# Move the reciprocal-square-root refinement of the layer norm from GpSimd to the Vector engine, as products taken by `tensor_reduce`

A Trainium2 kernel in raw Bass, reviewed for correctness before it was run.

## The reference

~~~python
import numpy as np
import jax
import jax.numpy as jnp
def _softmax(x, axis=-1):
    return jax.nn.softmax(x, axis=axis)
def _gelu(x):
    return jax.nn.gelu(x, approximate=True)
def _silu(x):
    return jax.nn.silu(x)
def _sigmoid(x):
    return jax.nn.sigmoid(x)
def _layernorm(x, axis=-1, eps=1e-05):
    m = jnp.mean(x, axis=axis, keepdims=True)
    v = jnp.var(x, axis=axis, keepdims=True)
    return (x - m) / jnp.sqrt(v + eps)
def _scatter_add(tgt, idx, src, axis=0):
    return tgt.at[idx].add(src)
def _segment_sum(src, seg, n):
    return jax.ops.segment_sum(src, seg, n)
kernel_name = 'mk_gnn_resnorm_d1_gnn_r32_82b123'
def setup_inputs(seed: int=0):
    np.random.seed(seed)
    _w = jnp.asarray
    def _rec_inputs():
        import jax
        import jax.numpy as jnp
        _gk = jax.random.key(seed)
        x = -1.686e-05 + 1 * jax.random.normal(jax.random.fold_in(_gk, 1), (50000, 160), jnp.float32)
        src = jax.random.randint(jax.random.fold_in(_gk, 2), (50000,), 0, 50000, jnp.int32)
        dst = jnp.minimum((50000 * jax.random.uniform(jax.random.fold_in(_gk, 3), (50000,)) ** 2.0).astype(jnp.int32), 49999)
        _o = jnp.argsort(dst, stable=True)
        src = src[_o]
        dst = dst[_o]
        edge_attr_4 = -0.000107899 + 1.00008 * jax.random.normal(jax.random.fold_in(_gk, 12), (50000, 4), jnp.float32)
        edge_attr_8 = 0.000398945 + 1.00003 * jax.random.normal(jax.random.fold_in(_gk, 13), (50000, 8), jnp.float32)
        node_vec1 = jax.random.uniform(jax.random.fold_in(_gk, 14), (50000, 1), jnp.float32, 0.0, 1)
        return (x, src, dst, edge_attr_4, edge_attr_8, node_vec1)
    x, src, dst, edge_attr_4, edge_attr_8, node_vec1 = _rec_inputs()
    def _L0_gnn_setup():
        import jax, jax.numpy as jnp
        import numpy as np
        INV3 = 1.0 / np.sqrt(3.0)
        def _fctp(x_s, x_v, attr, w0, w1):
            s = x_s @ w0 * (1.0 / np.sqrt(x_s.shape[-1])) * attr
            v = jnp.einsum('nud,uw->nwd', x_v, w1) * (1.0 / np.sqrt(x_v.shape[-2])) * attr[..., None]
            return (s, v)
        key = jax.random.key(seed)
        ks = jax.random.split(key, 16)
        N, E = (50000, 25000)
        inp = {'node_input': jax.random.normal(ks[0], (N, 160), jnp.float32), 'node_attr': jnp.ones((N, 1), jnp.float32), 'edge_attr': jax.random.normal(ks[1], (E, 4), jnp.float32), 'edge_scalars': jax.random.normal(ks[2], (E, 8), jnp.float32), 'sc_w0': jax.random.normal(ks[3], (64, 64), jnp.float32), 'sc_w1': jax.random.normal(ks[4], (32, 32), jnp.float32), 'lin1_w0': jax.random.normal(ks[5], (64, 64), jnp.float32), 'lin1_w1': jax.random.normal(ks[6], (32, 32), jnp.float32), 'fc_w1': jax.random.normal(ks[7], (8, 64), jnp.float32), 'fc_w2': jax.random.normal(ks[8], (64, 192), jnp.float32), 'lin2_w0': jax.random.normal(ks[9], (96, 64), jnp.float32), 'lin2_w1': jax.random.normal(ks[10], (96, 32), jnp.float32), 'lin3_w': jax.random.normal(ks[11], (96, 1), jnp.float32), 'edge_src': jax.random.randint(ks[12], (E,), 0, N), 'edge_dst': jax.random.randint(ks[13], (E,), 0, N), 'num_neighbors': 16}
        return inp
    _L0_gnn_all = _L0_gnn_setup()
    _L0_gnn_in = {k: v for k, v in _L0_gnn_all.items() if k in ('sc_w0', 'sc_w1', 'lin1_w0', 'lin1_w1', 'fc_w1', 'fc_w2', 'lin2_w0', 'lin2_w1', 'lin3_w')}
    del _L0_gnn_all
    return {'x': x, 'src': src, 'dst': dst, 'edge_attr_4': edge_attr_4, 'edge_attr_8': edge_attr_8, 'node_vec1': node_vec1, 'L0_gnn_sc_w0': _L0_gnn_in['sc_w0'], 'L0_gnn_sc_w1': _L0_gnn_in['sc_w1'], 'L0_gnn_lin1_w0': _L0_gnn_in['lin1_w0'], 'L0_gnn_lin1_w1': _L0_gnn_in['lin1_w1'], 'L0_gnn_fc_w1': _L0_gnn_in['fc_w1'], 'L0_gnn_fc_w2': _L0_gnn_in['fc_w2'], 'L0_gnn_lin2_w0': _L0_gnn_in['lin2_w0'], 'L0_gnn_lin2_w1': _L0_gnn_in['lin2_w1'], 'L0_gnn_lin3_w': _L0_gnn_in['lin3_w']}
def reference(x, src, dst, edge_attr_4, edge_attr_8, node_vec1, L0_gnn_sc_w0, L0_gnn_sc_w1, L0_gnn_lin1_w0, L0_gnn_lin1_w1, L0_gnn_fc_w1, L0_gnn_fc_w2, L0_gnn_lin2_w0, L0_gnn_lin2_w1, L0_gnn_lin3_w):
    import jax
    import jax.numpy as jnp
    def _L0_gnn_ref(node_input, node_attr, edge_attr, edge_scalars, sc_w0, sc_w1, lin1_w0, lin1_w1, fc_w1, fc_w2, lin2_w0, lin2_w1, lin3_w, edge_src, edge_dst, num_neighbors):
        import jax, jax.numpy as jnp
        import numpy as np
        INV3 = 1.0 / np.sqrt(3.0)
        def _fctp(x_s, x_v, attr, w0, w1):
            s = x_s @ w0 * (1.0 / np.sqrt(x_s.shape[-1])) * attr
            v = jnp.einsum('nud,uw->nwd', x_v, w1) * (1.0 / np.sqrt(x_v.shape[-2])) * attr[..., None]
            return (s, v)
        N = node_input.shape[0]
        h = jax.nn.silu(edge_scalars @ fc_w1 * (1.0 / np.sqrt(8.0)))
        weight = h @ fc_w2 * (1.0 / np.sqrt(64.0))
        xs, xv = (node_input[:, :64], node_input[:, 64:].reshape(N, 32, 3))
        sc_s, sc_v = _fctp(xs, xv, node_attr, sc_w0, sc_w1)
        f_s, f_v = _fctp(xs, xv, node_attr, lin1_w0, lin1_w1)
        gs = f_s[edge_src]
        gv = f_v[edge_src]
        ys, yv = (edge_attr[:, :1], edge_attr[:, 1:])
        w1_, w2_ = (weight[:, :64], weight[:, 64:128])
        w3_, w4_ = (weight[:, 128:160], weight[:, 160:192])
        m0a = gs * ys * w1_
        m0b = jnp.sum(gv * yv[:, None, :], -1) * INV3 * w4_
        m1a = gs[..., None] * yv[:, None, :] * w2_[..., None]
        m1b = gv * ys[..., None] * w3_[..., None]
        E = m0a.shape[0]
        edge_feat = jnp.concatenate([m0a, m0b, m1a.reshape(E, 192), m1b.reshape(E, 96)], -1)
        mid = jax.ops.segment_sum(edge_feat, edge_dst, num_segments=N)
        mid = mid / np.sqrt(float(num_neighbors))
        mid_s, mid_v = (mid[:, :96], mid[:, 96:].reshape(N, 96, 3))
        c_s, c_v = _fctp(mid_s, mid_v, node_attr, lin2_w0, lin2_w1)
        conv = jnp.concatenate([c_s, c_v.reshape(N, -1)], -1)
        scfeat = jnp.concatenate([sc_s, sc_v.reshape(N, -1)], -1)
        angle = 0.1 * (mid_s @ lin3_w) * (1.0 / np.sqrt(96.0)) * node_attr
        return jnp.cos(angle) * scfeat + jnp.sin(angle) * conv
    x = _layernorm(x + _L0_gnn_ref(x, node_vec1, edge_attr_4, edge_attr_8, L0_gnn_sc_w0, L0_gnn_sc_w1, L0_gnn_lin1_w0, L0_gnn_lin1_w1, L0_gnn_fc_w1, L0_gnn_fc_w2, L0_gnn_lin2_w0, L0_gnn_lin2_w1, L0_gnn_lin3_w, src, dst, 16), axis=-1)
    return x
_drawn_inputs = setup_inputs
def setup_inputs(seed=0):
    import zlib
    import numpy as np
    out = dict(_drawn_inputs(seed))
    spreads = {}
    factors = {'edge_attr_4': 8.0,
     'edge_attr_8': 8.0,
     'L0_gnn_lin1_w0': 8.0,
     'L0_gnn_lin1_w1': 8.0,
     'L0_gnn_fc_w1': 8.0,
     'L0_gnn_fc_w2': 8.0,
     'L0_gnn_lin2_w0': 8.0,
     'L0_gnn_lin2_w1': 8.0,
     'L0_gnn_lin3_w': 8.0}
    for name, (base, spread) in spreads.items():
        noise = np.random.default_rng([zlib.crc32(name.encode()), seed]).standard_normal(out[name].shape)
        drawn = base * np.exp(spread * noise) if base else spread * noise
        out[name] = jnp.asarray(drawn.astype(out[name].dtype))
    for name, factor in factors.items():
        out[name] = (out[name] * factor).astype(out[name].dtype)
    return out
~~~

## The kernel before

This version passed the check below.

Parts that the change does not touch are left out, as marked.

~~~python
import concourse.bass as bass
from concourse import mybir
from contextlib import ExitStack
import math
import numpy as np
P = 128
NS, NV, MU = 64, 96, 32
ROW = NS + NV
ROWA = ROW + 1
NW = 2 * NS + 2 * MU
EDGE_S = 8
OUTW = ROWA + MU
G = 4
SPARE = 8
RING = 48
X_RING = 48
GATHER_SEMS = 16
AHEAD = 60
TAIL = 8
SLOTS = 4
CHUNK = 4
ROUNDS = 2
ZEROING = 3
BATCH = 7
LOADED = 3
STAGED = 4
Y_RING = 18
EPS = 1e-5
NEIGHBORS = 16.0
CONSTANTS = {
    "ident": (P, P), "weight": (P, 2 * P), "fc_w1": (2 * EDGE_S, 2 * NS), "fc_w2": (P, NW), "lin1_a": (P, ROW),
    "lin1_b": (NS, 2 * NS), "lin2_a": (P, NS + 1 + MU), "lin2_b": (P, OUTW), "sc_a": (P, ROW), "sc_b": (P, 2 * NS),
}
def batches_of(groups, first, last):
    sizes = first + [BATCH] * ((groups - sum(first) - sum(last)) // BATCH) + last
    starts = [sum(sizes[:b]) for b in range(len(sizes))]
    return list(zip(starts, sizes))
def wait(eng, sem, count):
    if count > 0:
        eng.wait_ge(sem, count)
def gnn_program(nc, xa, x_odd, x_last, src, dst, dst_rows, ea4, ea8t, constants, acc, out):
    fp32, i32 = mybir.dt.float32, mybir.dt.int32
    ALU, ACT = mybir.AluOpType, mybir.ActivationFunctionType
    NT = dst.shape[1]
    NPAIR = NT // 2
    NG = NT // G
    NODES = NT * P
    BATCHES = batches_of(NG, [2, BATCH - 2], [])
    NB = len(BATCHES)
    LOAD_OF = [(b, i) for b, (_, count) in enumerate(BATCHES) for i in range(count)]
    STATS = batches_of(NG, [], [4, BATCH - 4])
    NK = len(STATS)
    STAT_OF = [(k, i) for k, (_, count) in enumerate(STATS) for i in range(count)]
    REFINE = 10
    TAIL_FIRST, TAIL_MIDDLE = STATS[NK - 3][0], STATS[NK - 2][0]
    def after(k):
        g, count = STATS[k]
        return g + count
    def batch_rows(t, b):
        g, count = BATCHES[b]
        return t[g * G * P:(g + count) * G * P, :].rearrange("(p j) c -> p j c", p=P)
    ZEROS = acc.shape[0] // (SPARE * P)
    acc_z = acc.rearrange("(c p k) r -> c p (k r)", p=P, k=SPARE)
    with ExitStack() as ctx:
        def sb(name, shape, dt=fp32):
            return ctx.enter_context(nc.sbuf_tensor(name, shape, dt))
        def ps(name):
            return ctx.enter_context(nc.psum_tensor(name, [P, 512], fp32))
        def sem(name):
            return ctx.enter_context(nc.semaphore(name))
# ... lines 71 to 77 left out
        dst_f = sb("dst_f", [P, NT])
        spare_row = sb("spare_row", [P, NT], i32)
        to_spare = sb("to_spare", [P, NT])
        ea4_sb = sb("ea4_sb", [P, NT, 4])
        src_sb = sb("src_sb", [P, NT], i32)
        row_sb = sb("row_sb", [P, NT], i32)
        dst_i = row_sb
        is_last = sb("is_last", [P, NT])
        dstrow_sb = sb("dstrow_sb", [P, ROUNDS, 2 * CHUNK + 1, P], i32)
        CS_COLUMNS = LOADED * BATCH * G * ROWA
        shared = sb("shared", [P, CS_COLUMNS + Y_RING * G * ROW])
        cs_sb = shared[:, 0:CS_COLUMNS].rearrange("p (b j c) -> p b j c", b=LOADED, c=ROWA)
        y_sb = shared[:, CS_COLUMNS:CS_COLUMNS + Y_RING * G * ROW].rearrange("p (s j c) -> p s j c", s=Y_RING, c=ROW)
        at = 0
        def edge(columns):
            nonlocal at
            at += columns
            return shared[:, at - columns:at]
        comb_sb = edge(RING * 2 * ROWA).rearrange("p (s j c) -> p s j c", s=RING, j=2)
        feat_sb = edge(SLOTS * 2 * OUTW).rearrange("p (s j c) -> p s j c", s=SLOTS, j=2)
        xt_sb = edge(2 * 3 * P).rearrange("p (s c) -> p s c", s=2)
        h_sb = edge(2 * P).rearrange("p (s c) -> p s c", s=2)
        f_sb = edge(2 * 2 * ROW).rearrange("p (s j c) -> p s j c", s=2, j=2)
        q_sb = edge(SLOTS * 2 * 4).rearrange("p (s j c) -> p s j c", s=SLOTS, j=2)
        tm_sb = edge(2 * 3 * MU).rearrange("p (j d c) -> p j d c", j=2, d=3)
# ... lines 103 to 112 left out
        XN_COLUMNS = LOADED * BATCH * G * ROWA
        x_shared = sb("x_shared", [P, XN_COLUMNS + LOADED * BATCH * G * (ROW - P)])
        xn_sb = x_shared[:, 0:XN_COLUMNS].rearrange("p (b j c) -> p b j c", b=LOADED, c=ROWA)
        xl_sb = x_shared[:, XN_COLUMNS:].rearrange("p (b c) -> p b c", b=LOADED)
        x_sb = x_shared[:, 0:X_RING * 2 * ROWA].rearrange("p (s c) -> p s c", s=X_RING)
        xnt_zeros = sb("xnt_zeros", [P, max(SPARE * ROWA, 2 * (G + 1) * P)])
        xnt_sb = xnt_zeros[:, 0:2 * (G + 1) * P].rearrange("p (s c) -> p s c", s=2)
        zeros = xnt_zeros[:, 0:SPARE * ROWA]
        NJ = BATCH * G
        angles = sb("angles", [P, 3, NJ])
        turns = sb("turns", [P, BATCH, G + 1])
        reduced = sb("reduced", [P, BATCH, G + 1])
        red = sb("red", [P, 2, NJ])
        redabs = sb("redabs", [P, NJ])
        trig = sb("trig", [P, 2, 2, NJ])
        trig_a = sb("trig_a", [P, 2, 2, NJ])
        stats = sb("stats", [P, 2, NJ, 9])
        mdiff = sb("mdiff", [P, NJ])
        mdiff2 = sb("mdiff2", [P, BATCH, G + 1])
        msum = sb("msum", [P, BATCH, G + 1])
        var = sb("var", [P, 2, NJ])
        guess = sb("guess", [P, 2, NJ])
        fix = sb("fix", [P, NJ])
        fix2 = sb("fix2", [P, NJ])
        root = sb("root", [P, NJ])
        rstd_mean = sb("rstd_mean", [P, STAGED, 2, NJ])
        shift = sb("shift", [P, STAGED, NJ])
        XTZ, FPT, OC, W = (ctx.enter_context(nc.psum_tensor(n, [P, 2, 512], fp32)) for n in ("XTZ", "FPT", "OC", "W"))
        XT, Z, F, PT, OUT, COMB = XTZ[:, 0, :], XTZ[:, 1, :], FPT[:, 0, :], FPT[:, 1, :], OC[:, 0, :], OC[:, 1, :]
        xnt_banks = (XTZ, FPT)
        sc_banks = (W, OC)
        consts = sem("consts")
        idx_in = sem("idx_in")
        zeroed_tile = sem("zeroed_tile")
        acc_zeroed = [sem(f"acc_zeroed{s}") for s in range(ZEROING)]
        prep = sem("prep")
        weights_scaled = sem("weights_scaled")
        gathered = [sem(f"gathered{s}") for s in range(GATHER_SEMS)]
        src_in = sem("src_in")
        e8_in = [sem(f"e8_in{s}") for s in range(ROUNDS)]
# ... lines 153 to 155 left out
        prodt_ready, out_ready, comb_ready = sem("prodt_ready"), sem("out_ready"), sem("comb_ready")
        h_done, xt_copied, f_copied, pt_copied = sem("h_done"), sem("xt_copied"), sem("f_copied"), sem("pt_copied")
        out_copied, comb_copied = sem("out_copied"), sem("comb_copied")
        q_done, prod_done, feat_done = sem("q_done"), sem("prod_done"), sem("feat_done")
        same_done, row_done = sem("same_done"), sem("row_done")
        tm_done, ts_done, vq_done, cnt_done, spare_done = (sem(n) for n in ("tm_done", "ts_done", "vq_done", "cnt_done", "spare_done"))
        last_done = sem("last_done")
        xn_in = [sem(f"xn_in{s}") for s in range(LOADED)]
        xl_in = [sem(f"xl_in{s}") for s in range(LOADED)]
        acc_in = [sem(f"acc_in{s}") for s in range(LOADED)]
        stored = [sem(f"stored{s}") for s in range(Y_RING)]
        xnt_ready, xnt_copied, sc_ready = sem("xnt_ready"), sem("xnt_copied"), sem("sc_ready")
        multiplied, angled, red_done, abs_done, trig_done, triga_done = (
            sem(n) for n in ("multiplied", "angled", "red_done", "abs_done", "trig_done", "triga_done"))
        times_sine, x_added, y_done, stats_done = sem("times_sine"), sem("x_added"), sem("y_done"), sem("stats_done")
        moments, guess_done, refined, mean_done, shift_done = (
            sem(n) for n in ("moments", "guess_done", "refined", "mean_done", "shift_done"))
        norm_done, norm_pool, norm_dve = sem("norm_done"), sem("norm_pool"), sem("norm_dve")
        chain = sem("chain")
        block = ctx.enter_context(nc.Block())
        @block.sync
        def _(sp):
            sp.dma_start(src_sb[:, :], src).then_inc(src_in, 16)
            sp.dma_start(constants_sb[:, :], constants).then_inc(consts, 16)
            sp.wait_ge(zeroed_tile, 1)
            for c in range(ZEROS):
                wait(sp, acc_zeroed[c % ZEROING], c // ZEROING * 16)
                sp.dma_start(acc_z[c, :, :], zeros[:, :]).then_inc(acc_zeroed[c % ZEROING], 16)
            for z in range(ZEROING):
                sp.wait_ge(acc_zeroed[z], 16 * len(range(z, ZEROS, ZEROING)))
            def load_x(b):
                g, count = BATCHES[b]
# ... lines 188 to 201 left out
            def store(s):
                b = max(k for k in range(NB) if BATCHES[k][0] <= s)
                g, count = BATCHES[b]
                sp.wait_ge(norm_done, s + 1)
                if s >= TAIL_FIRST:
                    sp.wait_ge(norm_dve, s + 1 - TAIL_FIRST)
# ... lines 208 to 220 left out
            for b in range(LOADED, NB):
                load_x(b)
                load_acc(b)
                g, count = BATCHES[b - 1]
                while stores < g - BATCH - 5:
                    store(stores)
                    stores += 1
# ... lines 228 to 233 left out
        def _(pool):
            pool.memset(zeros[:, :], 0.0).then_inc(zeroed_tile, 1)
            pool.memset(half_pi[:, :], math.pi / 2).then_inc(prep, 1)
            pool.iota(spare_row[:, :], pattern=[[0, NPAIR], [P, 2]], base=NODES, channel_multiplier=1).then_inc(prep, 1)
            def gather(n):
# ... lines 239 to 246 left out
                pool.indirect_dma_start(
                    out=x_sb[:, slot, j * ROWA:(j + 1) * ROWA], out_offset=None, in_=(xa, x_odd)[j],
                    in_offset=bass.IndirectOffsetOnAxis(ap=src_sb[:, n:n + 1], axis=0),
                ).then_inc(gathered[sem_at], 16)
            def scatter(t):
# ... lines 252 to 257 left out
                pool.indirect_dma_start(
                    out=acc, out_offset=bass.IndirectOffsetOnAxis(ap=row_sb[:, t:t + 1], axis=0),
                    in_=comb_sb[:, k % RING, j, :], in_offset=None, compute_op=ALU.add,
                ).then_inc(scattered[j], 16)
            pool.wait_ge(src_in, 16)
# ... lines 263 to 272 left out
            def multiply_angle(b):
# ... lines 274 to 277 left out
                if b:
                    pool.wait_ge(red_done, b)
                pool.tensor_tensor(out=angles[:, 0, 0:n], in0=cs_sb[:, slot, 0:n, ROW], in1=xn_sb[:, slot, 0:n, 0],
                                   op=ALU.mult).then_inc(multiplied, 1)
            def scale_trig(b):
                n = BATCHES[b][1] * G
                pool.wait_ge(trig_done, b + 1)
                if b >= 2:
                    over, groups = BATCHES[b - 2]
                    pool.wait_ge(y_done, over + groups)
                    pool.wait_ge(times_sine, over + groups)
                attr = xn_sb[:, b % LOADED, 0:n, 0]
                for h in range(2):
                    last = pool.tensor_tensor(out=trig_a[:, b % 2, h, 0:n], in0=trig[:, b % 2, h, 0:n], in1=attr, op=ALU.mult)
                last.then_inc(triga_done, 1)
            def root_of(k):
                n, at = STATS[k][1] * G, k * REFINE
                v, w, t, u, y = var[:, k % 2, 0:n], guess[:, k % 2, 0:n], fix[:, 0:n], fix2[:, 0:n], root[:, 0:n]
                c = math.sqrt(ROW)
                pool.wait_ge(guess_done, k + 1)
                if k >= STAGED:
                    pool.wait_ge(norm_done, after(k - STAGED))
                    pool.wait_ge(shift_done, k - STAGED + 1)
                if k:
                    pool.wait_ge(refined, at)
                pool.tensor_tensor(out=t, in0=w, in1=w, op=ALU.mult).then_inc(refined, 1)
                yield
                pool.wait_ge(refined, at + 1)
                pool.tensor_tensor(out=t, in0=t, in1=v, op=ALU.mult).then_inc(refined, 1)
                yield
                pool.wait_ge(refined, at + 2)
                pool.tensor_scalar(u, t, 0.375, -1.25, ALU.mult, ALU.add).then_inc(refined, 1)
                yield
                pool.wait_ge(refined, at + 3)
                pool.tensor_tensor(out=t, in0=t, in1=u, op=ALU.mult).then_inc(refined, 1)
                yield
                pool.wait_ge(refined, at + 4)
                pool.tensor_scalar(u, t, 1.0, 1.875, ALU.mult, ALU.add).then_inc(refined, 1)
                yield
                pool.wait_ge(refined, at + 5)
                pool.tensor_tensor(out=y, in0=w, in1=u, op=ALU.mult).then_inc(refined, 1)
                yield
                pool.wait_ge(refined, at + 6)
                pool.tensor_tensor(out=t, in0=y, in1=y, op=ALU.mult).then_inc(refined, 1)
                yield
                pool.wait_ge(refined, at + 7)
                pool.tensor_tensor(out=t, in0=t, in1=v, op=ALU.mult).then_inc(refined, 1)
                yield
                pool.wait_ge(refined, at + 8)
                pool.tensor_scalar(u, t, -0.5 * c, 1.5 * c, ALU.mult, ALU.add).then_inc(refined, 1)
                yield
                pool.wait_ge(refined, at + 9)
                pool.tensor_tensor(out=rstd_mean[:, k % STAGED, 0, 0:n], in0=y, in1=u, op=ALU.mult).then_inc(refined, 1)
                yield
            def conv_times_sine(g):
                b, i = LOAD_OF[g]
                rows = slice(i * G, (i + 1) * G)
                if i == 0:
                    pool.wait_ge(triga_done, b + 1)
                cs = cs_sb[:, b % LOADED, rows, 0:ROW]
                sine = trig_a[:, b % 2, 1, rows].rearrange("p (g o) -> p g o", o=1).to_broadcast([P, G, ROW])
                pool.tensor_tensor(out=cs, in0=cs, in1=sine, op=ALU.mult).then_inc(times_sine, 1)
            def add_x(g):
                b, i = LOAD_OF[g]
                rows = slice(i * G, (i + 1) * G)
                cs = cs_sb[:, b % LOADED, rows, 0:ROW]
                pool.wait_ge(times_sine, g + 1)
                pool.tensor_tensor(out=cs, in0=cs, in1=xn_sb[:, b % LOADED, rows, 1:ROWA], op=ALU.add).then_inc(x_added, 1)
            def normalize_tail(g):
                k, i = STAT_OF[g]
                pool.wait_ge(shift_done, k + 1)
                n, y = i * G + 3, y_sb[:, g % Y_RING, 3, :]
                pool.tensor_scalar(y, y, rstd_mean[:, k % STAGED, 0, n:n + 1], shift[:, k % STAGED, n:n + 1],
                                   ALU.mult, ALU.add).then_inc(norm_pool, 1)
            for b in range(2):
                multiply_angle(b)
                scale_trig(b)
            conv_times_sine(0)
            behind = iter(())
            for g in range(NG):
                b, i = LOAD_OF[g]
                count = BATCHES[b][1]
                for k in range(NK - 1):
                    if g == after(k) + 2:
                        behind = root_of(k)
                if i == min(5, count - 1) and b >= 1 and b + 1 < NB:
                    scale_trig(b + 1)
                if g + 1 < NG:
                    conv_times_sine(g + 1)
                next(behind, None)
                next(behind, None)
                add_x(g)
                if i == 2 and b + 1 < NB:
                    multiply_angle(b + 1)
                next(behind, None)
                next(behind, None)
            for _ in behind:
                pass
            for g in range(TAIL_FIRST, TAIL_MIDDLE):
                normalize_tail(g)
            for _ in root_of(NK - 1):
                pass
        @block.tensor
        def _(pe):
            pe.wait_ge(consts, 16)
            pe.wait_ge(weights_scaled, 1)
            def combine(t):
                e, j = t // 2, t % 2
                if j == 0:
                    pe.wait_ge(feat_done, e + 1)
                    pe.wait_ge(same_done, e + 1)
                wait(pe, comb_copied, t)
                out_rows = COMB[:, j * ROWA:(j + 1) * ROWA]
                last = nc.tensor.matmul(out_rows, same_sb[:, e % SLOTS, j, 0:P], feat_sb[:, e % SLOTS, j, 0:ROWA],
                                        start=True, stop=t == 0)
                if t > 0:
                    b, i = (t - 1) // 2, (t - 1) % 2
# ... lines 395 to 397 left out
            for k in range(-1, NPAIR + 4):
# ... lines 399 to 421 left out
                if 0 <= k < NPAIR:
                    pe.wait_ge(xt_copied, k + 1)
                    wait(pe, f_copied, k)
                    for j in range(2):
                        nc.tensor.matmul(F[:, j * ROW:(j + 1) * ROW], xt_sb[:, k % 2, j * P:(j + 1) * P],
                                         lin1_a_sb[:, :], start=j == 0, stop=False)
                    last = nc.tensor.matmul(F[:, 0:2 * ROW].rearrange("p (j c) -> p j c", j=2)[:, :, 0:NS],
                                            xt_sb[0:NS, k % 2, 2 * P:3 * P],
                                            lin1_b_sb[:, :].rearrange("p (j c) -> p j c", j=2), start=False, stop=True)
# ... lines 431 to 437 left out
                if a < NPAIR:
# ... lines 439 to 444 left out
                    wait(pe, xt_copied, a)
                    for b, column in enumerate((1, ROWA + ROW - P, 1 + P)):
                        last = nc.tensor.transpose(XT[:, b * P:(b + 1) * P], x_sb[:, a % X_RING, column:column + P],
                                                   ident_sb[:, :])
# ... lines 449 to 463 left out
            def self_connection(g):
# ... lines 465 to 468 left out
                for h in range(2):
                    for j in range(2):
                        nc.tensor.matmul(banks[:, h, j * ROW:(j + 1) * ROW], xnt[:, (2 * h + j) * P:(2 * h + j + 1) * P],
                                         sc_a_sb[:, :], start=j == 0, stop=False)
                for h in range(2):
                    r = h * NS
                    last = nc.tensor.matmul(banks[:, h, 0:2 * ROW].rearrange("p (j c) -> p j c", j=2)[:, :, NV:ROW],
                                            xnt[r:r + NS, G * P:(G + 1) * P],
                                            sc_b_sb[r:r + NS, :].rearrange("p (j c) -> p j c", j=2),
# ... lines 478 to 487 left out
        def _(act):
# ... lines 489 to 508 left out
            CHUNKS = NPAIR // CHUNK
# ... lines 510 to 560 left out
            def normalize(s):
                k, i = STAT_OF[s]
                act.wait_ge(shift_done, k + 1)
                y = y_sb[:, s % Y_RING, :, :]
                for j in range(G if s < TAIL_FIRST else 2):
                    n = i * G + j
                    last = nc.scalar.activation(y[:, j, :], y[:, j, :], ACT.Identity, bias=shift[:, k % STAGED, n:n + 1],
                                                scale=rstd_mean[:, k % STAGED, 0, n:n + 1])
                last.then_inc(norm_done, 1)
            copy_transposed(0)
            for b in range(2):
# ... lines 572 to 589 left out
        def _(dve):
# ... lines 591 to 593 left out
            for w, s in ((fc_w2_sb, s64), (lin1_a_sb[0:NV, :], s32), (lin1_a_sb[NV:P, :], s64), (lin1_b_sb, s64), (sc_a_sb[0:NV, :], s32), (sc_a_sb[NV:P, :], s64), (sc_b_sb, s64),
                         (lin2_a_sb, s96), (lin2_b_sb, s96)):
                last = nc.vector.tensor_scalar(w[:, :], w[:, :], s, None, ALU.mult)
            last.then_inc(chain, 1)
            dve.wait_ge(chain, 1)
            nc.vector.tensor_scalar(lin2_a_sb[0:NS, NS:NS + 1], lin2_a_sb[0:NS, NS:NS + 1], 0.1, None, ALU.mult)
            nc.vector.tensor_scalar(lin2_b_sb[NV:P, :], lin2_b_sb[NV:P, :], 1.0 / math.sqrt(3.0), None,
                                    ALU.mult).then_inc(chain, 1)
            dve.wait_ge(chain, 2)
            nc.vector.tensor_scalar(lin2_b_sb[NV:P, ROW:ROWA], lin2_b_sb[NV:P, ROW:ROWA], 0.1, None,
                                    ALU.mult).then_inc(weights_scaled, 1)
            dve.wait_ge(idx_in, 32)
# ... lines 606 to 610 left out
            for k in range(NPAIR + 3):
                d = k - 3
                if d >= 0:
                    o = feat_sb[:, d % SLOTS, :, :]
                    dve.wait_ge(out_copied, d + 1)
                    nc.vector.tensor_tensor(
                        vq_sb[:, :, :, :],
                        o[:, :, ROWA:OUTW].rearrange("p j (c o) -> p j c o", o=1).to_broadcast([P, 2, MU, 3]),
                        q_sb[:, d % SLOTS, :, 1:4].rearrange("p j (o c) -> p j o c", o=1).to_broadcast([P, 2, MU, 3]),
                        ALU.mult).then_inc(vq_done, 1)
                    chunk = d // CHUNK
# ... lines 622 to 624 left out
                    for j in range(2):
                        r = d % CHUNK * 2 + j
                        last = nc.vector.tensor_scalar(same_sb[:, d % SLOTS, j, :].rearrange("p (b e) -> p b e", b=2),
                                                       dstrow_sb[:, chunk % ROUNDS, r:r + 2, :],
                                                       dst_f[:, 2 * d + j:2 * d + j + 1], None, ALU.is_equal)
                    last.then_inc(same_done, 1)
                    dve.wait_ge(vq_done, d + 1)
                    nc.vector.tensor_tensor(o[:, :, 0:NV], o[:, :, 0:NV],
                                            vq_sb[:, :, :, :].rearrange("p j c o -> p j (c o)"),
                                            ALU.add).then_inc(feat_done, 1)
                    dve.wait_ge(same_done, d + 1)
                    for j in range(2):
                        last = nc.vector.tensor_tensor_reduce(
                            out=junk_sb[:, j, :], in0=same_sb[:, d % SLOTS, j, :], in1=weight_sb[:, :], scale=1.0,
                            scalar=0.0, op0=ALU.mult, op1=ALU.add, accum_out=later_cnt[:, d % 2, j:j + 1])
                    last.then_inc(cnt_done, 1)
                if k < NPAIR:
                    dve.wait_ge(gathered[k % GATHER_SEMS], (k // GATHER_SEMS + 1) * 32)
                    nc.vector.tensor_tensor(q_sb[:, k % SLOTS, :, :], ea4_sb[:, 2 * k:2 * k + 2, :],
                                            x_sb[:, k % X_RING, 0:2 * ROWA:2 * ROWA - 1].rearrange(
                                                "p (j o) -> p j o", o=1).to_broadcast([P, 2, 4]),
                                            ALU.mult).then_inc(q_done, 1)
                if d >= 0:
                    dve.wait_ge(cnt_done, d + 1)
                    nc.vector.scalar_tensor_tensor(shift_sb[:, d % 2, :], later_cnt[:, d % 2, :], 0.0,
                                                   to_spare[:, 2 * d:2 * d + 2], ALU.is_gt, ALU.mult
                                                   ).then_inc(spare_done, 1)
                    nc.vector.tensor_scalar(is_last[:, 2 * d:2 * d + 2], later_cnt[:, d % 2, :], 1.0, None,
                                            ALU.is_lt).then_inc(last_done, 1)
                if k < NPAIR:
# ... lines 655 to 657 left out
                    dve.wait_ge(f_copied, k + 1)
                    nc.vector.tensor_tensor(tm_sb[:, :, :, :], f[:, :, NS:ROW].rearrange("p j (d c) -> p j d c", d=3),
                                            q[:, :, 1:4].rearrange("p j (d o) -> p j d o", o=1).to_broadcast([P, 2, 3, MU]),
                                            ALU.mult).then_inc(tm_done, 1)
                if d >= 0:
                    dve.wait_ge(spare_done, d + 1)
                    nc.vector.tensor_tensor(row_sb[:, 2 * d:2 * d + 2], shift_sb[:, d % 2, :],
                                            dst_f[:, 2 * d:2 * d + 2], ALU.add).then_inc(row_done, 1)
                if k < NPAIR:
                    dve.wait_ge(w_ready, k + 1)
# ... lines 668 to 672 left out
                    nc.vector.tensor_reduce(ts_sb[:, :, :], tm_sb[:, :, :, :].rearrange("p j d c -> p j c d"),
                                            mybir.AxisListType.X, ALU.add).then_inc(ts_done, 1)
                    for j in range(2):
                        nc.vector.scalar_tensor_tensor(
                            pb_sb[:, k % 2, j, 0:NV].rearrange("p (d c) -> p d c", d=3),
                            f[:, j, NS:ROW].rearrange("p (d c) -> p d c", d=3), q[:, j, 0:1],
                            w[:, j, 2 * NS:2 * NS + MU].rearrange("p (o c) -> p o c", o=1).to_broadcast([P, 3, MU]),
                            ALU.mult, ALU.mult)
                    nc.vector.tensor_tensor(pa_sb[:, k % 2, :, NS:P], f[:, :, 0:NS], w[:, :, NS:2 * NS], ALU.mult)
                    dve.wait_ge(ts_done, k + 1)
                    nc.vector.tensor_tensor(pb_sb[:, k % 2, :, NV:P], ts_sb[:, :, :], w[:, :, 2 * NS + MU:NW],
                                            ALU.mult).then_inc(prod_done, 1)
            C1 = 6.28125
            C2 = 2.0 * math.pi - C1
            MAGIC = 1.5 * 2.0 ** 23
            PI = 3.1415925
            ANGLE_LINKS, MOMENT_LINKS = 4, 5
            X = mybir.AxisListType.X
            def by_group(t, count):
                return t[:, 0:count * G].rearrange("p (i j) -> p i j", j=G)
            def angle(b):
                count = BATCHES[b][1]
                n, at = count * G, b * ANGLE_LINKS
                tu, rd = turns[:, 0:count, 0:G], reduced[:, 0:count, 0:G]
                dve.wait_ge(multiplied, b + 1)
                nc.vector.tensor_scalar(tu, by_group(angles[:, 0, :], count), 1.0 / (2.0 * math.pi), MAGIC,
                                        ALU.mult, ALU.add).then_inc(angled, 1)
                yield
                dve.wait_ge(angled, at + 1)
                nc.vector.tensor_scalar(by_group(angles[:, 1, :], count), tu, -MAGIC, -C1, ALU.add, ALU.mult).then_inc(angled, 1)
                yield
                nc.vector.tensor_scalar(by_group(angles[:, 2, :], count), tu, -MAGIC, -C2, ALU.add, ALU.mult).then_inc(angled, 1)
                yield
                dve.wait_ge(angled, at + 3)
                nc.vector.tensor_reduce(rd, angles[:, :, 0:n].rearrange("p k (i j) -> p i j k", j=G), X, ALU.add
                                        ).then_inc(angled, 1)
                yield
                dve.wait_ge(angled, at + ANGLE_LINKS)
                if b >= 2:
                    dve.wait_ge(trig_done, b - 1)
                nc.vector.tensor_scalar(by_group(red[:, b % 2, :], count), rd, -PI, PI, ALU.max, ALU.min).then_inc(red_done, 1)
                yield
            def moments_of(k):
                count = STATS[k][1]
                n, at = count * G, k * MOMENT_LINKS
                st, md2, ms = stats[:, k % 2, 0:n, :], mdiff2[:, 0:count, 0:G], msum[:, 0:count, 0:G]
                dve.wait_ge(stats_done, after(k))
                nc.vector.tensor_reduce(mdiff[:, 0:n], st[:, :, 1:5:3], X, ALU.subtract).then_inc(moments, 1)
                yield
                nc.vector.tensor_reduce(ms, st[:, :, 1:5:3].rearrange("p (i j) k -> p i j k", j=G), X, ALU.add).then_inc(moments, 1)
                yield
                dve.wait_ge(moments, at + 1)
                nc.vector.tensor_reduce(md2, by_group(mdiff, count).rearrange("p i (j o) -> p i j o", o=1).to_broadcast([P, count, G, 2]),
                                        X, ALU.mult).then_inc(moments, 1)
                yield
                dve.wait_ge(moments, at + 3)
                nc.vector.tensor_scalar(st[:, :, 8].rearrange("p (i j) -> p i j", j=G), md2, ROW / 4.0, ROW * EPS,
                                        ALU.mult, ALU.add).then_inc(moments, 1)
                yield
                dve.wait_ge(moments, at + 4)
                if k >= 2:
                    dve.wait_ge(refined, (k - 1) * REFINE)
                nc.vector.tensor_reduce(var[:, k % 2, 0:n], st[:, :, 2:9:3], X, ALU.add).then_inc(moments, 1)
                yield
                dve.wait_ge(moments, at + 5)
                nc.vector.tensor_scalar(guess[:, k % 2, 0:n].bitcast(i32), var[:, k % 2, 0:n].bitcast(i32),
                                        -0.5, 1597463007.0, ALU.mult, ALU.add).then_inc(guess_done, 1)
                yield
                if k >= STAGED:
                    dve.wait_ge(shift_done, k - STAGED + 1)
                nc.vector.tensor_scalar(by_group(rstd_mean[:, k % STAGED, 1, :], count), ms, -0.5, None, ALU.mult).then_inc(mean_done, 1)
                yield
            def mean_shift(k):
                n = STATS[k][1] * G
                dve.wait_ge(refined, (k + 1) * REFINE)
                dve.wait_ge(mean_done, k + 1)
                if k >= STAGED:
                    dve.wait_ge(norm_done, after(k - STAGED))
                nc.vector.tensor_reduce(shift[:, k % STAGED, 0:n], rstd_mean[:, k % STAGED, :, 0:n].rearrange("p r n -> p n r"),
                                        X, ALU.mult).then_inc(shift_done, 1)
            def y_tile(g, j):
                b, i = LOAD_OF[g]
                n = i * G + j
                if j == 0:
                    dve.wait_ge(sc_ready, g + 1)
                    dve.wait_ge(x_added, g + 1)
                    if i == 0:
                        dve.wait_ge(triga_done, b + 1)
                    if g >= Y_RING:
                        dve.wait_ge(stored[g % Y_RING], g // Y_RING * 16)
                tile = nc.vector.scalar_tensor_tensor(
                    y_sb[:, g % Y_RING, j, :], sc_banks[g % 2][:, j // 2, j % 2 * ROW:(j % 2 + 1) * ROW],
                    trig_a[:, b % 2, 0, n:n + 1], cs_sb[:, b % LOADED, n, 0:ROW], ALU.mult, ALU.add)
                if j == G - 1:
                    tile.then_inc(y_done, 1)
# ... lines 768 to 774 left out
            def normalize_tail(g, tiles):
                k, i = STAT_OF[g]
                dve.wait_ge(shift_done, k + 1)
                for j in tiles:
                    n = i * G + j
                    y = y_sb[:, g % Y_RING, j, :]
                    last = nc.vector.tensor_scalar(y, y, rstd_mean[:, k % STAGED, 0, n:n + 1], shift[:, k % STAGED, n:n + 1],
                                                   ALU.mult, ALU.add)
                last.then_inc(norm_dve, 1)
            for b in range(2):
                for _ in angle(b):
                    pass
            ahead, behind = iter(()), iter(())
            for g in range(NG + 1):
                if g < NG:
                    b, i = LOAD_OF[g]
                    if i == 3 and b + 1 < NB:
                        ahead = angle(b + 1)
                for k in range(NK - 1):
                    if g == after(k) + 1:
                        behind = moments_of(k)
                for j in range(G):
                    if g < NG:
                        y_tile(g, j)
                    next(behind, None)
                for j in range(G):
                    if g:
                        stats_tile(g - 1, j)
                    next(behind, None)
                    next(ahead, None)
                for _ in ahead:
                    pass
                for k in range(NK - 2):
                    if g == after(k) + 4:
                        mean_shift(k)
            for _ in behind:
                pass
            for _ in moments_of(NK - 1):
                pass
            mean_shift(NK - 2)
            for g in range(TAIL_FIRST, TAIL_MIDDLE):
                normalize_tail(g, (2,))
            mean_shift(NK - 1)
            for g in range(TAIL_MIDDLE, NG):
                normalize_tail(g, (2, 3))
# ... lines 820 to 892 left out
def kernel(x, src, dst, edge_attr_4, edge_attr_8, node_vec1, L0_gnn_sc_w0, L0_gnn_sc_w1, L0_gnn_lin1_w0,
# ... lines 894 to 902 left out
    args = {k: nc.dram_tensor(k, a.shape, mybir.dt.from_np(a.dtype), kind="ExternalInput").ap()
            for k, a in arrays.items()}
    args["acc"] = nc.dram_tensor("acc", [(tiles + SPARE) * P, ROWA], mybir.dt.float32, kind="Internal").ap()
    args["out"] = nc.dram_tensor("out", [tiles * P, ROW], mybir.dt.float32, kind="ExternalOutput").ap()
# ... lines 907 to 911 left out
~~~

## The change

The layer norm's 1/sqrt(variance) was seeded on the Vector engine and refined in ten chained steps on GpSimd. This version runs the whole refinement inside the `moments_of` generator on the Vector engine. Each product is a `tensor_reduce` with `mult` over a pair axis, and the cubic correction is rewritten by completing the square so that it needs only squares and affine steps. The steps stay interleaved with the `y_tile` and `stats_tile` work, and the cross-engine handoffs through `guess_done` and `refined` disappear.

~~~diff
--- before.py
+++ after.py
@@ -50,9 +50,8 @@
     LOAD_OF = [(b, i) for b, (_, count) in enumerate(BATCHES) for i in range(count)]
     STATS = batches_of(NG, [], [4, BATCH - 4])
     NK = len(STATS)
     STAT_OF = [(k, i) for k, (_, count) in enumerate(STATS) for i in range(count)]
-    REFINE = 10
     TAIL_FIRST, TAIL_MIDDLE = STATS[NK - 3][0], STATS[NK - 2][0]
     def after(k):
         g, count = STATS[k]
         return g + count
@@ -129,13 +128,12 @@
         stats = sb("stats", [P, 2, NJ, 9])
         mdiff = sb("mdiff", [P, NJ])
         mdiff2 = sb("mdiff2", [P, BATCH, G + 1])
         msum = sb("msum", [P, BATCH, G + 1])
-        var = sb("var", [P, 2, NJ])
-        guess = sb("guess", [P, 2, NJ])
-        fix = sb("fix", [P, NJ])
-        fix2 = sb("fix2", [P, NJ])
-        root = sb("root", [P, NJ])
+        newton = sb("newton", [P, 2, 4, NJ])
+        centred = sb("centred", [P, BATCH, G + 1])
+        factors = sb("factors", [P, 2, 2, BATCH, G + 1])
+        factors2 = sb("factors2", [P, 2, BATCH, G + 1])
         rstd_mean = sb("rstd_mean", [P, STAGED, 2, NJ])
         shift = sb("shift", [P, STAGED, NJ])
         XTZ, FPT, OC, W = (ctx.enter_context(nc.psum_tensor(n, [P, 2, 512], fp32)) for n in ("XTZ", "FPT", "OC", "W"))
         XT, Z, F, PT, OUT, COMB = XTZ[:, 0, :], XTZ[:, 1, :], FPT[:, 0, :], FPT[:, 1, :], OC[:, 0, :], OC[:, 1, :]
@@ -167,10 +165,10 @@
         xnt_ready, xnt_copied, sc_ready = sem("xnt_ready"), sem("xnt_copied"), sem("sc_ready")
         multiplied, angled, red_done, abs_done, trig_done, triga_done = (
             sem(n) for n in ("multiplied", "angled", "red_done", "abs_done", "trig_done", "triga_done"))
         times_sine, x_added, y_done, stats_done = sem("times_sine"), sem("x_added"), sem("y_done"), sem("stats_done")
-        moments, guess_done, refined, mean_done, shift_done = (
-            sem(n) for n in ("moments", "guess_done", "refined", "mean_done", "shift_done"))
+        moments, root_done, mean_done, shift_done = (
+            sem(n) for n in ("moments", "root_done", "mean_done", "shift_done"))
         norm_done, norm_pool, norm_dve = sem("norm_done"), sem("norm_pool"), sem("norm_dve")
         chain = sem("chain")
         block = ctx.enter_context(nc.Block())
         @block.sync
@@ -289,47 +287,8 @@
                 attr = xn_sb[:, b % LOADED, 0:n, 0]
                 for h in range(2):
                     last = pool.tensor_tensor(out=trig_a[:, b % 2, h, 0:n], in0=trig[:, b % 2, h, 0:n], in1=attr, op=ALU.mult)
                 last.then_inc(triga_done, 1)
-            def root_of(k):
-                n, at = STATS[k][1] * G, k * REFINE
-                v, w, t, u, y = var[:, k % 2, 0:n], guess[:, k % 2, 0:n], fix[:, 0:n], fix2[:, 0:n], root[:, 0:n]
-                c = math.sqrt(ROW)
-                pool.wait_ge(guess_done, k + 1)
-                if k >= STAGED:
-                    pool.wait_ge(norm_done, after(k - STAGED))
-                    pool.wait_ge(shift_done, k - STAGED + 1)
-                if k:
-                    pool.wait_ge(refined, at)
-                pool.tensor_tensor(out=t, in0=w, in1=w, op=ALU.mult).then_inc(refined, 1)
-                yield
-                pool.wait_ge(refined, at + 1)
-                pool.tensor_tensor(out=t, in0=t, in1=v, op=ALU.mult).then_inc(refined, 1)
-                yield
-                pool.wait_ge(refined, at + 2)
-                pool.tensor_scalar(u, t, 0.375, -1.25, ALU.mult, ALU.add).then_inc(refined, 1)
-                yield
-                pool.wait_ge(refined, at + 3)
-                pool.tensor_tensor(out=t, in0=t, in1=u, op=ALU.mult).then_inc(refined, 1)
-                yield
-                pool.wait_ge(refined, at + 4)
-                pool.tensor_scalar(u, t, 1.0, 1.875, ALU.mult, ALU.add).then_inc(refined, 1)
-                yield
-                pool.wait_ge(refined, at + 5)
-                pool.tensor_tensor(out=y, in0=w, in1=u, op=ALU.mult).then_inc(refined, 1)
-                yield
-                pool.wait_ge(refined, at + 6)
-                pool.tensor_tensor(out=t, in0=y, in1=y, op=ALU.mult).then_inc(refined, 1)
-                yield
-                pool.wait_ge(refined, at + 7)
-                pool.tensor_tensor(out=t, in0=t, in1=v, op=ALU.mult).then_inc(refined, 1)
-                yield
-                pool.wait_ge(refined, at + 8)
-                pool.tensor_scalar(u, t, -0.5 * c, 1.5 * c, ALU.mult, ALU.add).then_inc(refined, 1)
-                yield
-                pool.wait_ge(refined, at + 9)
-                pool.tensor_tensor(out=rstd_mean[:, k % STAGED, 0, 0:n], in0=y, in1=u, op=ALU.mult).then_inc(refined, 1)
-                yield
             def conv_times_sine(g):
                 b, i = LOAD_OF[g]
                 rows = slice(i * G, (i + 1) * G)
                 if i == 0:
@@ -352,32 +311,20 @@
             for b in range(2):
                 multiply_angle(b)
                 scale_trig(b)
             conv_times_sine(0)
-            behind = iter(())
             for g in range(NG):
                 b, i = LOAD_OF[g]
                 count = BATCHES[b][1]
-                for k in range(NK - 1):
-                    if g == after(k) + 2:
-                        behind = root_of(k)
                 if i == min(5, count - 1) and b >= 1 and b + 1 < NB:
                     scale_trig(b + 1)
                 if g + 1 < NG:
                     conv_times_sine(g + 1)
-                next(behind, None)
-                next(behind, None)
                 add_x(g)
                 if i == 2 and b + 1 < NB:
                     multiply_angle(b + 1)
-                next(behind, None)
-                next(behind, None)
-            for _ in behind:
-                pass
             for g in range(TAIL_FIRST, TAIL_MIDDLE):
                 normalize_tail(g)
-            for _ in root_of(NK - 1):
-                pass
         @block.tensor
         def _(pe):
             pe.wait_ge(consts, 16)
             pe.wait_ge(weights_scaled, 1)
@@ -685,12 +632,14 @@
             C1 = 6.28125
             C2 = 2.0 * math.pi - C1
             MAGIC = 1.5 * 2.0 ** 23
             PI = 3.1415925
-            ANGLE_LINKS, MOMENT_LINKS = 4, 5
+            ANGLE_LINKS, MOMENT_LINKS = 4, 15
             X = mybir.AxisListType.X
             def by_group(t, count):
                 return t[:, 0:count * G].rearrange("p (i j) -> p i j", j=G)
+            def twice(t, count):
+                return t.rearrange("p i (j o) -> p i j o", o=1).to_broadcast([P, count, G, 2])
             def angle(b):
                 count = BATCHES[b][1]
                 n, at = count * G, b * ANGLE_LINKS
                 tu, rd = turns[:, 0:count, 0:G], reduced[:, 0:count, 0:G]
@@ -728,24 +677,66 @@
                 dve.wait_ge(moments, at + 3)
                 nc.vector.tensor_scalar(st[:, :, 8].rearrange("p (i j) -> p i j", j=G), md2, ROW / 4.0, ROW * EPS,
                                         ALU.mult, ALU.add).then_inc(moments, 1)
                 yield
+                v, h = newton[:, k % 2, 0, 0:n], newton[:, k % 2, 2, 0:n]
+                guess, factor = factors[:, k % 2, 0, 0:count, 0:G], factors[:, k % 2, 1, 0:count, 0:G]
+                off = centred[:, 0:count, 0:G]
+                s375 = math.sqrt(0.375)
                 dve.wait_ge(moments, at + 4)
-                if k >= 2:
-                    dve.wait_ge(refined, (k - 1) * REFINE)
-                nc.vector.tensor_reduce(var[:, k % 2, 0:n], st[:, :, 2:9:3], X, ALU.add).then_inc(moments, 1)
+                nc.vector.tensor_reduce(v, st[:, :, 2:9:3], X, ALU.add).then_inc(moments, 1)
                 yield
                 dve.wait_ge(moments, at + 5)
-                nc.vector.tensor_scalar(guess[:, k % 2, 0:n].bitcast(i32), var[:, k % 2, 0:n].bitcast(i32),
-                                        -0.5, 1597463007.0, ALU.mult, ALU.add).then_inc(guess_done, 1)
+                nc.vector.tensor_scalar(guess.bitcast(i32), by_group(newton[:, k % 2, 0, :], count).bitcast(i32),
+                                        -0.5, 1597463007.0, ALU.mult, ALU.add).then_inc(moments, 1)
+                yield
+                dve.wait_ge(moments, at + 6)
+                nc.vector.tensor_reduce(by_group(newton[:, k % 2, 1, :], count), twice(guess, count), X, ALU.mult).then_inc(moments, 1)
+                yield
+                dve.wait_ge(moments, at + 7)
+                nc.vector.tensor_reduce(h, newton[:, k % 2, 0:2, 0:n].rearrange("p r n -> p n r"), X, ALU.mult).then_inc(moments, 1)
+                yield
+                dve.wait_ge(moments, at + 8)
+                nc.vector.tensor_scalar(off, by_group(newton[:, k % 2, 2, :], count), s375, -5.0 / 3.0 * s375,
+                                        ALU.mult, ALU.add).then_inc(moments, 1)
+                yield
+                dve.wait_ge(moments, at + 9)
+                nc.vector.tensor_reduce(by_group(newton[:, k % 2, 3, :], count), twice(off, count), X, ALU.mult).then_inc(moments, 1)
+                yield
+                dve.wait_ge(moments, at + 10)
+                nc.vector.tensor_scalar(factor, by_group(newton[:, k % 2, 3, :], count), 1.0, 5.0 / 6.0,
+                                        ALU.mult, ALU.add).then_inc(moments, 1)
+                yield
+                dve.wait_ge(moments, at + 11)
+                y, final = factors2[:, 0, 0:count, 0:G], factors2[:, 1, 0:count, 0:G]
+                c = math.sqrt(ROW)
+                nc.vector.tensor_reduce(y, factors[:, k % 2, :, 0:count, 0:G].rearrange("p r i j -> p i j r"),
+                                        X, ALU.mult).then_inc(moments, 1)
+                yield
+                dve.wait_ge(moments, at + 12)
+                nc.vector.tensor_reduce(by_group(newton[:, k % 2, 1, :], count), twice(y, count), X, ALU.mult).then_inc(moments, 1)
+                yield
+                dve.wait_ge(moments, at + 13)
+                nc.vector.tensor_reduce(h, newton[:, k % 2, 0:2, 0:n].rearrange("p r n -> p n r"), X, ALU.mult).then_inc(moments, 1)
+                yield
+                dve.wait_ge(moments, at + 14)
+                nc.vector.tensor_scalar(final, by_group(newton[:, k % 2, 2, :], count), -0.5 * c, 1.5 * c,
+                                        ALU.mult, ALU.add).then_inc(moments, 1)
+                yield
+                dve.wait_ge(moments, at + 15)
+                if k >= STAGED:
+                    dve.wait_ge(norm_done, after(k - STAGED))
+                    dve.wait_ge(shift_done, k - STAGED + 1)
+                nc.vector.tensor_reduce(by_group(rstd_mean[:, k % STAGED, 0, :], count), factors2[:, :, 0:count, 0:G].rearrange("p r i j -> p i j r"),
+                                        X, ALU.mult).then_inc(root_done, 1)
                 yield
                 if k >= STAGED:
                     dve.wait_ge(shift_done, k - STAGED + 1)
                 nc.vector.tensor_scalar(by_group(rstd_mean[:, k % STAGED, 1, :], count), ms, -0.5, None, ALU.mult).then_inc(mean_done, 1)
                 yield
             def mean_shift(k):
                 n = STATS[k][1] * G
-                dve.wait_ge(refined, (k + 1) * REFINE)
+                dve.wait_ge(root_done, k + 1)
                 dve.wait_ge(mean_done, k + 1)
                 if k >= STAGED:
                     dve.wait_ge(norm_done, after(k - STAGED))
                 nc.vector.tensor_reduce(shift[:, k % STAGED, 0:n], rstd_mean[:, k % STAGED, :, 0:n].rearrange("p r n -> p n r"),
~~~

## The check

The check is the build for the chip, then a run in the instruction-level simulator with its race detector on. The run must end, and the outputs must be finite and agree with the reference within bounds. The ways it can end:

A. it passes
B. a data race: two accesses to the same memory (SBUF, PSUM or DRAM) that nothing orders, a PSUM bank conflict among them
C. a semaphore race: a wait that different increments can meet, or an increment or clear that is not ordered with a wait and can change what the wait sees
D. deadlock or hang: instructions wait on each other for ever, whether the build finds the cycle, the simulator stops, or the run times out
E. NaN or inf turns up in an output or on the way
F. wrong values: finite, but they differ from the reference by more than the check allows
G. a read of memory that was never written or still holds another tile's data, or an access out of bounds
H. the build refuses the kernel: no space, an operand or instruction that the hardware rules do not allow, or a check of the builder such as low-precision accumulation
I. the chip stops the program with an error

## The review, before the run

Sizes: 50000 nodes give NT = 392, so NG = 98. `STATS` is thirteen batches of 7, then 4 and 3, so NK = 15 and `after` gives 7, 14, ..., 91, 95, 98.

**Semaphore counts.** `moments` is raised by mdiff, ms, md2, st8, v, guess, square, h, off, off², factor, y, square, h and final. That is 15, and `MOMENT_LINKS` is now 15. Each wait names the step that produced its operand: `at + 5` before guess reads v, `at + 11` before the product of guess and factor, `at + 15` before the `rstd_mean` product. Every same-engine read after write is covered, including `ms`, which is read after `at + 15`. `root_done` and `mean_done` rise once per k, and `mean_shift` waits for k + 1 of each.

**Generator length.** There are now 17 yields, and the main loop makes 8 `next(behind, None)` calls per group. A batch starts at after(k)+1 and takes 8, 8 and 1 steps, ending at after(k)+3. `mean_shift(k)` is issued at after(k)+4, so it never waits on an unissued step. The tightest start is k = 13: it begins at g = 96 and ends on the first call of g = 98, the last trip of `range(NG + 1)`. Batch 12 runs from g = 92 to 94, so no unfinished generator is replaced. `moments_of(14)` is drained after the loop.

**Reuse of scratch.**
- Plane 1 of `newton` is rewritten after `at + 12`, and its reader is step 8. Plane 2 is rewritten after `at + 13`, and its reader is step 9.
- `centred`, `factors2` and `msum` are single buffered, but only the Vector engine touches them.
- The last `ms` read of k = 13 is issued before the final `stats_tile(97, ...)`, whose `stats_done` gates k = 14.

**`rstd_mean`.** The writer is now the Vector engine, and ScalarE is the remote reader until the tail. The wait `dve.wait_ge(norm_done, after(k - STAGED))` guards the slot, and `shift_done` covers the old `mean_shift` read. ScalarE sees new values through `shift_done`, which follows a wait on `root_done`. Pool's tail reads slot 12 % 4, which no later k rewrites.

**Deadlock.** The `norm_done` wait now sits in the Vector stream a little earlier than `mean_shift`. By then `y_tile(after(k)+2)` has waited on `stored` for group after(k)−16, which already implies that `norm_done` is beyond after(k)−28. For k = 14 the wait is 77, while `y_tile(97)` already needed group 79 stored. No new cycle appears.

**Removed Pool waits.** `multiply_angle`, `scale_trig`, `add_x` and `normalize_tail` in Pool each carry their own waits (`red_done`, `y_done`, `times_sine`, `shift_done`). None leans on `guess_done` or `refined`.

**Numerics.** off² = 0.375(h − 5/3)² = 0.375h² − 1.25h + 1.041667. Adding 5/6 gives the old 0.375h² − 1.25h + 1.875. The last step is still y·c(1.5 − 0.5·v·y²) with c = sqrt(160). The bit-trick seed keeps its constants.

**Shapes and uninitialised bytes.** `twice` yields [P, count, G, 2] against outputs of [P, count, G]; the `r` rearranges do the same. The pad column G is sliced away everywhere, so no unwritten NaN enters. A `mult` reduce over a zero-step pair was already used for `md2`. The old case had a dense input and a padded output; here several have the reverse, with equal element counts. `bitcast` between 4-byte types on a strided view changes no size.

**Space.** This deserves the least trust, because some allocations are not shown. The new scratch is 224 + 35 + 140 + 70 = 469 words against 196 before, or 1092 bytes more. Visible tensors plus constants come to about 52,200 words. The Trainium skill's SBUF page gives about 208 KiB usable, which is 53,248 words. The remaining edge buffers fit in the roughly 6,150 unused columns of `shared`, so about 4 KB should remain.

Chances: A 0.88, B 0.02, C 0.01, D 0.02, E 0.01, F 0.01, G 0.01, H 0.03, I 0.01.

Forecast: A

## The result

The version passed the check. It also gave the right result on a Trainium2 chip.

## Why

The simulator pass shows that nothing raced or hung and that the values stayed within bounds. The lines below are why, as far as the printed code reaches. No variant with a part left out is shown, so each "would have" is not run.

**Chain counts.** A generator for one batch raises `moments` fifteen times: mdiff, ms, md2, the column-8 term, v, guess, square, h, off, off squared, factor, y, square again, h again, final. `ANGLE_LINKS, MOMENT_LINKS = 4, 15` matches, so `at`, set to `k * MOMENT_LINKS`, is the true count when batch k begins.

All increments come from one engine in program order, so `dve.wait_ge(moments, at + 15)` means that the fifteenth step is finished. Had the constant stayed at 5, batch 0 would still have been right. From k = 1 on, every wait on `moments` would have been met by an increment older than its producer's, and the chain would have run without its semaphore order.

**Steps against calls.** The generator now has 17 yields, and the main loop calls `next(behind, None)` eight times per group. For k = 13, `after(13)` is 95 and the generator starts at g = 96. It takes 8 steps there, 8 at g = 97 and the last at g = 98, the final trip of `for g in range(NG + 1)`.

Regular batches finish at `after(k) + 3`, and `if g == after(k) + 4:` issues `mean_shift(k)` one trip later. That trip makes its own eight calls before `mean_shift(k)`, so 32 calls have been made by then. Sixteen more yields before the product into `rstd_mean` would have made 33 steps. The last step, which raises `mean_done`, would then have stood behind the `mean_done` wait on the same queue, which is a hang.

**The output slot.** The slot of `rstd_mean` that batch k writes was read by ScalarE for batch k − 4. `dve.wait_ge(norm_done, after(k - STAGED))` orders the two. The wait moved from Pool to Vector along with the writer.

Without it, that order would rest on other waits, those through the output ring among them. The wait closes no cycle. Before it, `y_tile(after(k) + 2)` has waited for the store of group `after(k) - 16`, and `store` itself waits on `sp.wait_ge(norm_done, s + 1)`.

**Scratch reuse.** `newton`, `factors`, `factors2` and `centred` are touched by Vector alone. The old wait on `refined` before rewriting `var` protected a Pool reader that no longer exists. `factors2` has one copy. Batch 13's read and batch 14's write are on one queue, with many waited steps between.

**Numerics.** off² is 0.375h² − 1.25h + 1.041667. The added `5.0 / 6.0` restores 1.875, the constant of the old polynomial. The final step keeps `-0.5 * c, 1.5 * c`. An error in the 5/6 would have scaled the refined root, and one last Newton step would have repaired it only in part.

**Padding.** `centred`, `factors` and `factors2` have G + 1 columns, and every access slices `0:G`, so the unwritten column is never read.

**Not settled.** The review's margin for SBUF space rested on an estimate, because some allocations are not printed. The pass shows that the build found room for the 1092 extra bytes per partition, not how much is left. No time is shown, so whether the move is faster is open.

## On a chip

The simulator alone leaves open whether each Vector step sees the previous step's result on silicon: the Trainium skill's VectorE page reports stale same-engine reads measured on trn2 where no semaphore stands between. The code puts a `moments` wait before each dependent step, and the chip run gave the right result. The speed on the chip rests on nothing shown.

## The review in hindsight

The forecast was right. Two counts decided it: fifteen increments against `MOMENT_LINKS`, and seventeen yields against eight calls per group. The second was carried through to the tight case, k = 13, which ends "on the first call of g = 98".

The deadlock step also held. It compared the moved `norm_done` wait with what `y_tile` had already required through `stored`, with numbers for k = 14 (77 against 79).

The place named as least trusted, SBUF space, was no problem. The review said that allocations were missing there, and it kept only a small chance for H.

One point was argued thinly. Reuse of `factors2` between k = 13 and k = 14 was closed with "only the Vector engine touches them". For these two batches `mean_shift(13)` comes after `moments_of(14)`, so no wait on `root_done` stands between the read and the rewrite. The order comes from the in-order queue and the waited steps between. The conclusion is the same.

## What to carry to other kernels

When a chain of steps moves to another engine, recount the increments per trip against the stride constant, and move the guards of the slot it writes along with the writer. Where the chain is a generator drained by a fixed number of calls, check that every batch finishes before the code that waits for its result is issued on the same queue. For a rewritten polynomial, expand it and compare each coefficient with the old one.
